# A change to a kernel

A Trainium2 kernel in raw Bass. Each change is traced through the code before it is run; then its result is given, and at the end why.

## The inputs

The reference program's inputs, by name, type and shape:

~~~text
x: float32 [16, 256, 32, 32]
L0_conv_Wp: float32 [768, 256]
L0_conv_bp: float32 [768]
L0_conv_Wo: float32 [256, 256]
L0_conv_bo: float32 [256]
L1_conv_norm_w: float32 [256]
L1_conv_norm_b: float32 [256]
L1_conv_qkv_w: float32 [768, 256]
L1_conv_proj_w: float32 [256, 256]
L1_conv_proj_b: float32 [256]
~~~

## The kernel

This version passes the check below. Parts that the changes do not touch are left out, as marked.

~~~python
import numpy as np
import concourse.bass as bass
import concourse.mybir as mybir
from contextlib import ExitStack
F32 = mybir.dt.float32
F32R = mybir.dt.float32r
ALU = mybir.AluOpType
ACT = mybir.ActivationFunctionType
AX = mybir.AxisListType
P = 128
B, C, HW = 16, 256, 32 * 32
HEADS, D = 4, 64
CC = C // P
JT = HW // P
HALF = 512
IT = HALF // P
# ... lines 17 to 19 left out
Q_SCALE = D ** -0.5
L1_SCALE = C ** -0.5
LEAD = 6
LAG = 2
PRO, BODY, LAST = "prologue", "body", "last"
LOOPS = B - 1
def heads(*hs):
    return [("H", h, c) for h in hs for c in range(2)]
L1_UNITS = [("L", 0, 1), ("L", 0, 0)]
REST_UNITS = [("H", 2, 1)] + heads(3)
NEXT_TILES = [(REST_UNITS[i // IT], i % IT) for i in range(LEAD)]
def tiles_of(units, gen):
    return [(u, it, gen) for u in units for it in range(IT)]
SCHEDULE = {
    PRO: (9 + LEAD, None,
        {0: "w0", 1: "w1", 2: "w2", 3: "K0", 4: "Q0", 5: "w3", 6: "w4", 7: "w5", 8: "Va", 9: "Vb", 14: "Q1", 16: "K1"},
# ... lines 36 to 48 stand in the diff
    units = {PRO: first_units, BODY: REST_UNITS + first_units + L1_UNITS, LAST: REST_UNITS + L1_UNITS}[kind]
    lead_in, gap, fill, stat, do = SCHEDULE[kind]
    real = tiles_of(units, 0)
    order = [None] * lead_in + real
# ... lines 53 to 62 left out
SLOTS = {k: make_slots(k) for k in (PRO, BODY, LAST)}
# ... lines 64 to 68 left out
def finished(slots, s):
    return [slots[k]["tile"][0] for k in value_slots(slots, s) if slots[k]["tile"][1] == IT - 1]
def ring_order(kind):
    out = []
    for sl in SLOTS[kind]:
# ... lines 74 to 87 stand in the diff
    u, it, _ = slots[k]["tile"]
    return [(u, 2 * it), (u, 2 * it + 1)]
def order_of(pick):
    return {k: pick(k) for k in (PRO, BODY, LAST)}
def done_fills(kind, skip=()):
# ... lines 93 to 96 left out
NO_HI = ("W0", "W1")
ORDER = {
    "ring_full": order_of(ring_order),
    "t_full": order_of(lambda k: per_slot(k, lambda sl, s: jts(sl, s) if sl[s]["tile"] else [])),
# ... lines 101 to 111 stand in the diff
    "acc_done": order_of(lambda k: per_slot(k, finished)),
    "split_hi": order_of(lambda k: tasks(k, ("x0", "x1", "y0", "y1", "VS", "O0", "O1a", "O1b", "h0", "h1"))),
    "split_lo": order_of(lambda k: tasks(k, ("x0", "x1", "y0", "y1", "O0", "O1a", "O1b", "h0", "h1"))),
    "v3_lo": order_of(lambda k: tasks(k, ("VS",))),
# ... lines 116 to 122 left out
class At:
    def __init__(self, kind, n):
        self.kind, self.n = kind, n
    def base(self, name):
        o = ORDER[name]
        if self.kind == PRO:
            return 0
        if self.kind == BODY:
            return self.n * len(o[BODY]) + len(o[PRO])
        return LOOPS * len(o[BODY]) + len(o[PRO]) - len([k for k in o[BODY] if k in NEXT_X])
    def back(self, name, key):
        before = [BODY] if self.kind == LAST else [PRO, BODY]
        found = {len(ORDER[name][k]) - ORDER[name][k].index(key) - 1 for k in before}
        assert len(found) == 1, (name, key, found)
        return found.pop()
    def of(self, name, key, previous=False):
# ... lines 139 to 145 stand in the diff
        if tile in ORDER[name][self.kind]:
            return self.of(name, tile)
        return self.of(name, (tile[0], tile[1], 1), previous=True)
    def of_unit(self, name, u):
        if (u, 0) in ORDER[name][self.kind]:
            return self.of(name, (u, 0))
        return self.of(name, (u, 1), previous=True)
    def ring_buffer(self, key):
        first = 0 if self.kind == PRO else len(ORDER["ring_full"][PRO])
        return (first + ORDER["ring_full"][self.kind].index(key)) % 2
def build_program(nc, x, Wp, bp, Wo, bo, norm_w, norm_b, qkv_w, proj_w, proj_b, out):
    x_t = x.rearrange("b (cc p) h w -> b cc p (h w)", p=P)
    out_t = out.rearrange("b (cc p) h w -> b cc p (h w)", p=P)
    ctx = ExitStack()
    with ctx:
        def sb(name, shape, dt=F32):
# ... lines 162 to 167 stand in the diff
        chan_lo = sb("chan_lo", [P, CC, HW], F32R)
        q_st = sb("q_st", [P, HEADS, HW], F32R)
# ... lines 170 to 176 stand in the diff
        og_hi = sb("og_hi", [P, CC, HW], F32R)
        og_lo = sb("og_lo", [P, CC, HW], F32R)
        v1_hi = sb("v1_hi", [P, JT, C], F32R)
        v1_lo = sb("v1_lo", [P, JT, C], F32R)
# ... lines 181 to 183 left out
        wo_lo = sb("wo_lo", [P, CC, C], F32R)
        a_hi = sb("a_hi", [P, CC, C], F32R)
        a_lo = sb("a_lo", [P, CC, C], F32R)
        b_hi = sb("b_hi", [P, CC, C], F32R)
# ... lines 188 to 199 stand in the diff
        varp = sb("varp", [P, CC])
        mhalf = sb("mhalf", [P, CC])
        rstd = sb("rstd", [P, CC])
        ga = sb("ga", [P, CC])
# ... lines 204 to 209 stand in the diff
        pj_t = probs[:, 5, 0:2 * C].rearrange("p (a c) -> p a c", c=C)
        rows = nc.dram_tensor("rden_rows", [2, HALF], F32, kind="Internal").ap()
        ring = [ctx.enter_context(nc.psum_tensor(f"ring{i}", [P, HW], F32)) for i in range(2)]
        tbank = [ctx.enter_context(nc.psum_tensor(f"tbank{i}", [P, HALF], F32)) for i in range(2)]
# ... lines 214 to 228 stand in the diff
        stored = sem("stored")
        wp_loaded, w_loaded, vec_loaded, const_made, bias_scaled = sem("wp_loaded"), sem("w_loaded"), sem("vec_loaded"), sem("const_made"), sem("bias_scaled")
        K_COPIES, Q_COPIES = 6, 3
        CHAIN = 3
        block = ctx.enter_context(nc.Block())
        def buf(unit, it):
            return unit[2] * IT + it
        def row_of(kind, u):
            if u[2] == 1:
                return rden_row[:, :]
            if u in (("H", 3, 0), ("H", 0, 0)):
# ... lines 240 to 248 stand in the diff
            return x_stage[:, :] if pair == 1 else o_f[:, 0, :]
        def stage_tasks(sl, kind, n):
            return [d for d in sl["do"] if not (final_pass(kind, n) and d in NEXT_X)]
        def attention_part(name):
            half = "ab".find(name[2:]) if name[2:] else None
            return int(name[1]), slice(0, HW) if half is None else slice(half * HALF, (half + 1) * HALF)
        def image_passes(kind, n):
            return 0 if kind == PRO else n if kind == BODY else LOOPS
# ... lines 257 to 261 left out
        def projections(kind, n):
            return 1 if kind == PRO else n + 2
        def sp_part(sp, kind, n):
# ... lines 265 to 268 left out
            def copy(dst, src, done):
                sp.dma_start(dst, src).then_inc(done, 16)
# ... lines 271 to 310 left out
            def spread_row(u, gen=0, reuse=None):
                sp.wait_ge(rden_unit, at.of("rden_unit", (u, gen)))
                row, cols = rows[u[2]].rearrange("(t p) -> p t", p=P), u[2] * IT
                sp.dma_start(row[:, 0:2], rden[:, cols:cols + 2], allow_slow_non_contiguous=True).then_inc(row_sent, 16)
                if reuse:
                    sp.wait_ge(S[reuse[0]], at.of(*reuse))
                sp.dma_start(row[:, 2:4], rden[:, cols + 2:cols + 4], allow_slow_non_contiguous=True).then_inc(row_sent, 16)
                sp.wait_ge(row_sent, 32 * at.of("rden_unit", (u, gen)))
                part = row_rows(u)
                sp.dma_start(row_of(kind, u)[part, :], rows[u[2]:u[2] + 1].to_broadcast([part.stop - part.start, HALF])
                             ).then_inc(row_back[u[2]], 16)
# ... lines 322 to 329 left out
            H21, H30, H31, H00, H01, H10, H11, H20 = REST_UNITS + heads(0, 1) + [("H", 2, 0)]
            if kind == PRO:
# ... lines 332 to 340 left out
                sp.wait_ge(split_lo, at.of("split_lo", "y0"))
# ... lines 342 to 345 left out
            elif kind == BODY:
# ... lines 347 to 354 left out
                duplicate_k(1)
                spread_row(H10, reuse=("ring_full", (H11, IT - 1, 0)))
                if another:
                    sp.wait_ge(split_lo, at.of("split_lo", "h1"))
# ... lines 359 to 378 stand in the diff
        def pe_part(pe, kind, n):
            at = At(kind, n)
            slots = SLOTS[kind]
            ring_keys = ORDER["ring_full"][kind]
            def products(dst, terms, start=True, stop=True):
                for i, (lhs, rhs) in enumerate(terms):
                    last = nc.tensor.matmul(dst, lhs, rhs, start=start and i == 0,
                                            stop=stop and i == len(terms) - 1)
                return last
            def take_ring(key):
                i = ring_keys.index(key)
                if i >= 2:
                    old, previous = ring_keys[i - 2], False
                elif kind == PRO:
                    return ring[at.ring_buffer(key)]
                else:
# ... lines 395 to 402 stand in the diff
            def scores(tile):
                (layer, h, c), it, gen = tile
                dst = take_ring(tile)
                q = slice((c * IT + it) * P, (c * IT + it + 1) * P)
                if layer == "H":
                    if c == 0 and it == 0 and h % 2 == 0:
                        pe.wait_ge(lo_done, at.of("lo_done", f"K{h // 2}"))
                        pe.wait_ge(k_dup[h // 2], projections(kind, n) * K_COPIES * 16)
                        pe.wait_ge(q_moved[h // 2], projections(kind, n) * Q_COPIES * 16)
# ... lines 412 to 415 left out
                else:
                    if tile[0] == L1_UNITS[0] and it == 0:
                        pe.wait_ge(lo_done, at.of("lo_done", "g1"))
# ... lines 419 to 423 left out
                last.then_inc(ring_full, 1)
            def by_channel(dst, w_hi, w_lo, a_h, a_l):
                for j in range(2):
                    cols = slice(j * HALF, (j + 1) * HALF)
# ... lines 428 to 437 left out
                return last
            def filler(name):
                dst = take_ring(name)
# ... lines 441 to 458 stand in the diff
                            (raw_l1[:, a, m * P:(m + 1) * P], raw_l1[:, 2 + a, :]) for a in range(2)])
                elif name == "w5":
                    pe.wait_ge(lo_done, at.of("lo_done", "w3"))
# ... lines 462 to 464 left out
                elif name[0] in "QK":
                    t, pair = "QK".index(name[0]), int(name[1])
                    if kind == PRO:
                        pe.wait_ge(lo_done, at.of("lo_done", "w1"))
                        pe.wait_ge(split_hi, at.of("split_hi", "x1"))
                        pe.wait_ge(split_lo, at.of("split_lo", "x1"))
                    elif name == "K0":
                        pe.wait_ge(split_hi, at.base("split_hi"))
                        pe.wait_ge(split_lo, at.base("split_lo"))
                    cols = slice(pair * P, (pair + 1) * P)
# ... lines 475 to 479 left out
                elif name[0] == "W":
                    pe.wait_ge(split_hi, at.of("split_hi", "O1b"))
                    pe.wait_ge(split_lo, at.of("split_lo", "O1b"))
                    cols = slice(int(name[1]) * P, (int(name[1]) + 1) * P)
                    last = by_channel(dst, [wo_hi[:, cc, cols] for cc in range(CC)],
                                      [wo_lo[:, cc, cols] for cc in range(CC)], og_hi, og_lo)
                elif name[0] == "g":
                    pe.wait_ge(split_hi, at.of("split_hi", "h1"))
                    pe.wait_ge(split_lo, at.of("split_lo", "h1"))
                    cols = slice(int(name[1]) * P, (int(name[1]) + 1) * P)
# ... lines 490 to 494 left out
                last.then_inc(ring_full, 1)
            def stat(name):
                if name == "bo":
                    pe.wait_ge(vec_loaded, 10 * 16)
                    pe.wait_ge(lo_done, at.of("lo_done", "w2"))
                    for m in range(CC):
                        last = products(acc[1][:, m:m + 1], [
                            (w[:, cc, m * P:(m + 1) * P].bitcast(F32), bias0[:, 2, cc:cc + 1])
                            for cc in range(CC) for w in (wo_hi, wo_lo)])
                    last.then_inc(stat_full, 1)
# ... lines 505 to 529 stand in the diff
                for u, jt in jts(slots, s):
                    i = ORDER["t_full"][kind].index((u, jt))
                    first, final = jt == 0, jt == JT - 1
                    if first:
                        k = order.index(u)
                        if u[0] == "L":
                            pe.wait_ge(acc_done, at.base("acc_done") + k)
                        elif kind != PRO and k < 2:
                            pe.wait_ge(acc_done, at.base("acc_done"))
                        elif k >= 2:
# ... lines 540 to 547 stand in the diff
                            pe.wait_ge(v3_lo, at.base("v3_lo"))
                        if u == L1_UNITS[0]:
                            pe.wait_ge(lo_done, at.of("lo_done", "vb"))
                    pe.wait_ge(thi_done, at.base("t_full") + i + 1)
                    hi, lo = pt_hi[:, jt % 4, :], pt_lo[:, jt % 4, :]
                    if u[0] == "H":
                        v = v_st[:, u[1], jt, :]
                        nc.tensor.matmul(acc[u[2]][:, :], v, hi, start=first, stop=False)
                        pe.wait_ge(tlo_done, at.base("t_full") + i + 1)
                        last = nc.tensor.matmul(acc[u[2]][:, :], v, lo, start=False, stop=final)
                    else:
# ... lines 559 to 562 left out
                        pe.wait_ge(tlo_done, at.base("t_full") + i + 1)
# ... lines 564 to 584 left out
        def act_part(act, kind, n):
            at = At(kind, n)
            slots = SLOTS[kind]
            def upper(dst, src, **kw):
                return nc.scalar.activation(dst, src, ACT.Identity, **kw)
            def exponent(tile):
                u, it, _ = tile
# ... lines 592 to 598 stand in the diff
                act.wait_ge(ring_full, at.of("ring_full", name))
                if name in ("w0", "w1"):
                    cc = int(name[1])
# ... lines 602 to 611 left out
                elif name[0] in "QK":
                    t, pair = "QK".index(name[0]), int(name[1])
                    dst = (q_st, k_hh)[t]
                    if kind == PRO:
                        if name == "K0":
                            act.wait_ge(vec_loaded, 10 * 16)
                            nc.scalar.activation(bias0[:, 0, :], bias0[:, 0, :], ACT.Copy,
                                                 scale=Q_SCALE).then_inc(bias_scaled, 1)
# ... lines 620 to 648 left out
            def task(name):
                if name[0] in "xy":
# ... lines 651 to 655 left out
                    upper(chan_hi[:, cc, :], stage_of(name)).then_inc(split_hi, 1)
                elif name == "VS":
                    if kind == BODY:
                        act.wait_ge(pv_done, at.of("pv_done", (("H", 3, 1), JT - 1)))
                    act.wait_ge(hi_done, at.of("hi_done", "Vb"))
                    upper(v_st[:, HEADS - 1, :, 0:D],
                          x_stage[:, 0:JT * D].rearrange("p (j d) -> p j d", d=D)).then_inc(split_hi, 1)
                elif name[0] == "O":
                    if name == "O0":
                        act.wait_ge(o_scaled, at.of("o_scaled", ("H", 1, 1)))
                        if kind == BODY:
                            act.wait_ge(ring_full, at.of("ring_full", (L1_UNITS[1], IT - 1, 0)))
                    else:
                        act.wait_ge(o_scaled, at.of("o_scaled", ("H", 3, "ab".index(name[2]))))
                    pair, cols = attention_part(name)
                    upper(og_hi[:, pair, cols], o_f[:, pair, cols]).then_inc(split_hi, 1)
                elif name in ("s0", "s1"):
                    m = int(name[1])
                    act.wait_ge(stat_taken, at.of("stat_taken", "G1"))
                    if m == 1:
                        act.wait_ge(stats_done, at.of("stats_done", "s0"))
                    nc.scalar.activation(o_f[:, 1, :], resid[:, m, :], ACT.Square, bias=ngm[:, m:m + 1],
# ... lines 678 to 687 stand in the diff
                    return
                act.wait_ge(pv_done, at.of("pv_done", (u, JT - 1)))
                if h == 0 and c == 0:
                    act.wait_ge(q_moved[0], projections(kind, n) * Q_COPIES * 16)
                if h == 2 and c == 0 and kind == BODY:
# ... lines 693 to 698 stand in the diff
                for u in [] if last_slot else done:
                    take_lower(u)
                if sl["tile"]:
                    for u, jt in jts(slots, s):
                        i = ORDER["t_full"][kind].index((u, jt))
                        act.wait_ge(t_full, at.base("t_full") + i + 1)
                        if i >= 4 or kind != PRO:
                            act.wait_ge(pv_done, at.base("t_full") + i + 1 - 4)
# ... lines 707 to 719 stand in the diff
            def lower(dst, src, hi, scale=None, bias=None):
                if scale is None and bias is None:
                    return nc.vector.tensor_tensor(dst, src, hi.bitcast(F32), ALU.subtract)
# ... lines 723 to 725 left out
            def fill_lo(name):
                src = ring[at.ring_buffer(name)]
                if name in NO_HI:
                    dve.wait_ge(ring_full, at.of("ring_full", name))
# ... lines 730 to 740 left out
                elif name == "w4":
                    last = lower(a_lo[:, :, :], src[:, 0:2 * C].rearrange("p (t c) -> p t c", t=2), a_hi[:, :, :],
                                 scale=L1_SCALE)
# ... lines 744 to 760 left out
                elif name[0] == "V":
                    half = "ab".index(name[1])
                    jt = slice(half * JT // 2, (half + 1) * JT // 2)
# ... lines 764 to 766 left out
                elif name[0] == "W":
                    m = int(name[1])
                    dve.wait_ge(resid_loaded, (image_passes(kind, n) + 1) * CC * 16)
                    last = nc.vector.scalar_tensor_tensor(resid[:, m, :], src[:, :], vecs[:, 0, m:m + 1],
# ... lines 771 to 774 left out
                else:
                    half = "ab".index(name[1])
                    jt = slice(half * JT // 2, (half + 1) * JT // 2)
# ... lines 778 to 784 stand in the diff
                elif name == "G1":
                    nc.vector.tensor_scalar(ngm[:, :], src[:, 0:CC], -1.0, None, ALU.mult).then_inc(stat_taken, 1)
                else:
                    nc.vector.tensor_scalar(varp[:, :], src[:, 0:CC], EPS, None, ALU.add).then_inc(stat_taken, 1)
            def task(name):
                if name == "VS":
# ... lines 791 to 831 stand in the diff
                for u in done if urgent else []:
                    take_result(u)
                if sl["stat"]:
                    take_stat(sl["stat"])
                if sl["tile"]:
                    for u, jt in jts(slots, s):
# ... lines 838 to 862 stand in the diff
                                   pattern=[[-GSIZE, P // GSIZE], [0, GSIZE]], channel_multiplier=1).then_inc(const_made, 1)
                pool.wait_ge(const_made, 4)
# ... lines 865 to 923 stand in the diff
            if gen == 1:
                units = [t[0] for t in (sl["tile"] for sl in SLOTS[at.kind]) if t and t[1] == 0]
                old = units[REST_UNITS.index(u) - 2]
                act.wait_ge(t_full, at.of("t_full", (old, JT - 1)))
# ... lines 928 to 930 left out
            if k >= 0:
                act.wait_ge(t_full, at.of("t_full", (units[k], JT - 1)))
            elif at.kind != PRO:
# ... lines 934 to 942 stand in the diff
            whole(sp, sp_part)
        @block.gpsimd
        def _(pool):
# ... lines 946 to 976 left out
~~~

## The check

Each version is built for the chip and then run in the instruction-level simulator with its race detector on. The run must end, and the outputs must be finite and agree with the reference within bounds. A version can fail by a data race, a semaphore race, a deadlock, NaN or inf, wrong values, a read of memory that it has not written, or a refusal by the build. The simulator fills memory that was never written with NaN and refuses most reads of bytes that still belong to an earlier tile. The race detector takes semaphore waits and drains, with what follows from them, as order. Queue order serves between TensorE's matmuls and transposes, except in the row-tile case below; on another engine it does not order a compute instruction's write after an earlier compute instruction's read, whatever the distance. It also counts as data races, when nothing orders them, two engines on one PSUM bank and 32-partition quadrant, reads included; two matmuls from different row tiles of one tiling mode into one bank and quadrant; and two Pool instructions in which different Q7 cores both read or both write the same 16 partitions, the cores being counted from each operand's start partition. A wait on an engine's compute instruction covers its earlier compute instructions. Most reads of SBUF or PSUM bytes last written under another tensor's name are refused, padding included.

## Change 1, to the kernel above

~~~diff
--- before.py
+++ after.py
@@ -36,13 +36,13 @@
         {10: "bo"},
         {0: ["x0", "x1"], 13: ["VS"], 20: ["y0"], 24: ["y1"], 33: ["O0"]}),
     BODY: (0, None,
-        {0: "K0", 1: "Q0", 7: "Va", 9: "Vb", 15: "W0", 16: "W1", 18: "Q1", 19: "K1", 22: "g0", 23: "g1", 26: "va", 30: "vb"},
-        {17: "G1", 19: "G2"},
-        {10: ["O1a"], 14: ["O1b"], 15: ["VS"], 17: ["s0"], 18: ["s1"], 19: ["m0", "h0"], 20: ["m1", "h1"], 34: ["y0"], 37: ["y1"], 38: ["O0"]}),
+        {0: "K0", 1: "Q0", 7: "Va", 9: "Vb", 16: "W0", 17: "W1", 18: "Q1", 19: "K1", 23: "g0", 24: "g1", 26: "va", 30: "vb"},
+        {18: "G1", 20: "G2"},
+        {11: ["O1a"], 14: ["VS"], 15: ["O1b"], 18: ["s0"], 19: ["s1"], 20: ["m0", "h0"], 21: ["m1", "h1"], 34: ["y0"], 37: ["y1"], 38: ["O0"]}),
     LAST: (0, (12, 14),
-        {14: "W0", 15: "W1", 18: "g0", 19: "g1", 20: "va", 22: "vb"},
-        {16: "G1", 17: "G2"},
-        {10: ["O1a"], 13: ["O1b"], 16: ["s0", "s1"], 17: ["m0", "m1", "h0", "h1"]}),
+        {15: "W0", 16: "W1", 18: "g0", 19: "g1", 20: "va", 22: "vb"},
+        {17: "G1", 18: "G2"},
+        {11: ["O1a"], 14: ["O1b"], 17: ["s0", "s1"], 18: ["m0", "m1", "h0", "h1"]}),
 }
 def make_slots(kind):
     first_units = heads(0, 1) + [("H", 2, 0)]
@@ -74,14 +74,23 @@
         out += [sl["fill"]] if sl["fill"] else []
         out += [sl["score"]] if sl["score"] else []
     return out
-def softmax_tile(kind, s):
+def softmax_tiles(kind, s):
     if s == 0:
-        return None if kind == PRO else (*NEXT_TILES[-1], 0)
-    return SLOTS[kind][s - 1]["score"]
+        return []
+    last = [SLOTS[kind][s]["score"]] if s == len(SLOTS[kind]) - 1 else []
+    return [t for t in [SLOTS[kind][s - 1]["score"]] + last if t]
+def norm_tiles(kind, s, late):
+    if late:
+        return [t for t in softmax_tiles(kind, s) if t[0][0] == "L" and t[1] == IT - 1]
+    return [t for t in softmax_tiles(kind, s - 1) if t[0][0] == "L" and t[1] != IT - 1] if s else []
+def rden_units(kind, s=None):
+    if s is None:
+        return [r for k in range(len(SLOTS[kind])) for r in rden_units(kind, k)]
+    return [(t[0], t[2]) for t in softmax_tiles(kind, s) if t[0][0] == "H" and t[1] == IT - 1]
 def softmax_order(kind):
-    return [t for t in (softmax_tile(kind, s) for s in range(len(SLOTS[kind]))) if t]
-def rden_units(kind):
-    return [(t[0], t[2]) for t in softmax_order(kind) if t[1] == IT - 1]
+    return [t for s in range(len(SLOTS[kind])) for t in softmax_tiles(kind, s)]
+def norm_order(kind):
+    return [t for s in range(len(SLOTS[kind])) for late in (False, True) for t in norm_tiles(kind, s, late)]
 def per_slot(kind, of):
     return [x for s in range(len(SLOTS[kind])) for x in of(SLOTS[kind], s)]
 def jts(slots, k):
@@ -101,11 +110,12 @@
     "pv_done": order_of(lambda k: per_slot(k, lambda sl, s: [j for v in value_slots(sl, s) for j in jts(sl, v)])),
     "max_done": order_of(softmax_order),
     "exp_done": order_of(softmax_order),
+    "rden_done": order_of(norm_order),
+    "norm_done": order_of(norm_order),
     "rden_unit": order_of(lambda k: rden_units(k)),
     "row_back0": order_of(lambda k: [r for r in rden_units(k) if r[0][2] == 0]),
     "row_back1": order_of(lambda k: [r for r in rden_units(k) if r[0][2] == 1]),
     "o_scaled": order_of(lambda k: [u for u in per_slot(k, finished) if u[0] == "H"]),
-    "part_done": order_of(lambda k: [(u, m) for u in per_slot(k, finished) if u[0] == "L" for m in range(CC)]),
     "hi_done": order_of(lambda k: done_fills(k, NO_HI)),
     "lo_done": order_of(done_fills),
     "acc_lower": order_of(lambda k: [u for u in per_slot(k, finished) if u[0] == "H"]),
@@ -139,7 +149,7 @@
         if previous:
             return self.base(name) - self.back(name, key)
         order = ORDER[name][self.kind]
-        if self.kind == BODY and isinstance(self.n, int):
+        if self.kind == BODY and isinstance(self.n, int) and self.n == LOOPS - 1:
             order = [k for k in order if k not in NEXT_X]
         return self.base(name) + order.index(key) + 1
     def of_tile(self, name, tile):
@@ -162,6 +172,9 @@
             return ctx.enter_context(nc.sbuf_tensor(name, shape, dt))
         def sem(name):
             return ctx.enter_context(nc.semaphore(name))
+        probs_at = (nc.sbuf_base + 31) // 32 * 32
+        probs = sb("probs", [P, 2 * IT, HW])
+        probs_word = nc.alloc_sbuf_tensor_at("probs_word", [P, 2 * IT, HW], F32R, offset=probs_at)
         x_stage = sb("x_stage", [P, HW])
         resid = sb("resid", [P, CC, HW])
         chan_hi = sb("chan_hi", [P, CC, HW], F32R)
@@ -170,7 +183,6 @@
         k_hh = sb("k_hh", [P, HEADS, HW], F32R)
         k_ll = sb("k_ll", [P, HEADS, HW], F32R)
         v_st = sb("v_st", [P, HEADS, JT, 2 * D], F32R)
-        probs = sb("probs", [P, 2 * IT, HW])
         pt_hi = sb("pt_hi", [P, 4, HALF], F32R)
         pt_lo = sb("pt_lo", [P, 4, HALF], F32R)
         o_f = sb("o_f", [P, CC, HW])
@@ -188,12 +200,13 @@
         b_lo = sb("b_lo", [P, CC, C], F32R)
         bias0 = sb("bias0", [P, 3, CC])
         vecs = sb("vecs", [P, 4, CC])
-        ident = sb("ident", [P, P])
         gmean = sb("gmean", [P, P])
+        ident_word = sb("ident_word", [P, P], F32R)
         negmax = sb("negmax", [P, 2 * IT])
         den = sb("den", [P, 2 * IT])
         rden = sb("rden", [P, 2 * IT])
         rden_row = sb("rden_row", [P, HALF])
+        ident = rden_row[:, 0:P]
         csum = sb("csum", [P, CC])
         ngm = sb("ngm", [P, CC])
         spread = sb("spread", [P, CC])
@@ -204,6 +217,9 @@
         gam = sb("gam", [P, CC])
         gb = sb("gb", [P, CC])
         raw_wp = probs[:, 0:2, :].rearrange("p a (b c) -> p (a b) c", c=C)
+        word_wp = probs_word[:, 0:2, :].rearrange("p a (b c) -> p (a b) c", c=C)
+        word_wo = probs_word[:, 2, 0:2 * C].rearrange("p (a c) -> p a c", c=C)
+        word_pj = probs_word[:, 2, 2 * C:4 * C].rearrange("p (a c) -> p a c", c=C)
         raw_wo = probs[:, 2, 0:2 * C].rearrange("p (a c) -> p a c", c=C)
         raw_pj = probs[:, 2, 2 * C:4 * C].rearrange("p (a c) -> p a c", c=C)
         raw_l1 = probs[:, 3:5, :].rearrange("p a (b c) -> p (a b) c", c=C)
@@ -214,15 +230,15 @@
         acc = [ctx.enter_context(nc.psum_tensor(f"acc{i}", [P, HALF], F32)) for i in range(2)]
         S = {name: sem(name) for name in ORDER}
         ring_full, t_full, pv_done = S["ring_full"], S["t_full"], S["pv_done"]
-        max_done, exp_done, rden_unit = S["max_done"], S["exp_done"], S["rden_unit"]
+        max_done, exp_done, rden_done = S["max_done"], S["exp_done"], S["rden_done"]
+        norm_done, rden_unit, o_scaled = S["norm_done"], S["rden_unit"], S["o_scaled"]
         row_back, row_sent = (S["row_back0"], S["row_back1"]), sem("row_sent")
-        o_scaled, part_done = S["o_scaled"], S["part_done"]
         hi_done, lo_done, acc_lower, acc_done = S["hi_done"], S["lo_done"], S["acc_lower"], S["acc_done"]
         split_hi, split_lo, v3_lo, h_done = S["split_hi"], S["split_lo"], S["v3_lo"], S["h_done"]
         stat_full, stat_taken = S["stat_full"], S["stat_taken"]
         stats_done, affine_done = S["stats_done"], S["affine_done"]
         thi_done, tlo_done = sem("thi_done"), sem("tlo_done")
-        chain = sem("chain")
+        chain, ident_made = sem("chain"), sem("ident_made")
         x_loaded, resid_loaded = sem("x_loaded"), sem("resid_loaded")
         k_dup = [sem("k_dup0"), sem("k_dup1")]
         q_moved = [sem("q_moved0"), sem("q_moved1")]
@@ -240,9 +256,9 @@
                 return resid[:, 0, 0:HALF] if kind == PRO else x_stage[:, HALF:HW]
             return q_st[:, 1, 0:HALF].bitcast(F32)
         def row_rows(u):
-            return slice(0, P) if u[0] == "L" else slice(D * (u[1] % 2), D * (u[1] % 2) + D)
+            return slice(D * (u[1] % 2), D * (u[1] % 2) + D)
         def final_pass(kind, n):
-            return kind == BODY and isinstance(n, int)
+            return kind == BODY and isinstance(n, int) and n == LOOPS - 1
         def stage_of(name):
             return o_f[:, 1, :] if name in ("x1", "h0") else x_stage[:, :]
         def lower_q(pair):
@@ -359,20 +375,16 @@
                     load_x(image, 0)
                 spread_row(H11, reuse=("o_scaled", H01))
                 spread_row(H20, reuse=("o_scaled", H10))
-                spread_row(L1_UNITS[0], reuse=("o_scaled", H11))
                 if another:
                     sp.wait_ge(split_lo, at.of("split_lo", "y0"))
                     load_x(image, 1)
-                spread_row(L1_UNITS[1], reuse=("o_scaled", H20))
                 store(L1_UNITS[0])
-                spread_row(H21, 1)
+                spread_row(H21, 1, reuse=("o_scaled", H11))
                 store(L1_UNITS[1])
             else:
                 spread_row(H30)
                 load_residual(B - 1)
                 spread_row(H31, reuse=("o_scaled", H21))
-                spread_row(L1_UNITS[0], reuse=("o_scaled", H31))
-                spread_row(L1_UNITS[1])
                 store(L1_UNITS[0])
                 store(L1_UNITS[1])
                 sp.wait_ge(stored, (B * 4 + 1) * 16)
@@ -395,8 +407,6 @@
                     old, previous = ORDER["ring_full"][BODY][i - 2], True
                 if isinstance(old, str):
                     pe.wait_ge(lo_done, at.of("lo_done", old))
-                elif previous and old[:2] == NEXT_TILES[-1]:
-                    pe.wait_ge(exp_done, at.of("exp_done", (*old[:2], 0)))
                 else:
                     pe.wait_ge(exp_done, at.of("exp_done", old, previous))
                 return ring[at.ring_buffer(key)]
@@ -441,18 +451,19 @@
                 if name in ("w0", "w1"):
                     if name == "w0":
                         pe.wait_ge(wp_loaded, 6 * 16)
+                        pe.wait_ge(ident_made, 1)
                         pe.wait_ge(const_made, 5)
                     cc = int(name[1])
                     for t in range(6):
-                        last = nc.tensor.transpose(dst[:, t * P:(t + 1) * P], raw_wp[:, t, cc * P:(cc + 1) * P], ident[:, :])
+                        last = nc.tensor.transpose(dst[:, t * P:(t + 1) * P].bitcast(F32R), word_wp[:, t, cc * P:(cc + 1) * P], ident_word[:, :])
                 elif name in ("w2", "w3"):
                     if name == "w2":
                         pe.wait_ge(w_loaded, 3 * 16)
-                    raw = raw_wo if name == "w2" else raw_pj
+                    raw = word_wo if name == "w2" else word_pj
                     for cc in range(CC):
                         for a in range(2):
-                            last = nc.tensor.transpose(dst[:, cc * C + a * P:cc * C + (a + 1) * P],
-                                                       raw[:, a, cc * P:(cc + 1) * P], ident[:, :])
+                            last = nc.tensor.transpose(dst[:, cc * C + a * P:cc * C + (a + 1) * P].bitcast(F32R),
+                                                       raw[:, a, cc * P:(cc + 1) * P], ident_word[:, :])
                 elif name == "w4":
                     for m in range(CC):
                         last = products(dst[:, m * C:(m + 1) * C], [
@@ -505,25 +516,26 @@
                     return
                 if name == "G1":
                     pe.wait_ge(lo_done, at.of("lo_done", "W1"))
-                    pe.wait_ge(acc_done, at.of("acc_done", ("H", 3, 1)))
+                    pe.wait_ge(acc_done, at.of("acc_done", ("H", 0, 0) if kind == BODY else ("H", 3, 0)))
                     moving = csum[:, :]
                 else:
-                    if kind == BODY:
-                        pe.wait_ge(acc_done, at.of("acc_done", ("H", 0, 0)))
                     pe.wait_ge(stats_done, at.of("stats_done", "s1"))
                     moving = spread[:, :]
-                products(acc[1 if name == "G1" else 0][:, 0:CC], [(gmean[:, :], moving)]).then_inc(stat_full, 1)
+                products(acc[0][:, 0:CC], [(gmean[:, :], moving)]).then_inc(stat_full, 1)
             def transposes(s):
                 u, it, _ = slots[s]["tile"]
                 if it == 0:
-                    pe.wait_ge(exp_done, at.of_tile("exp_done", (u, IT - 1, 0)))
+                    if u[0] == "L":
+                        pe.wait_ge(norm_done, at.of("norm_done", (u, IT - 1, 0)))
+                    else:
+                        pe.wait_ge(exp_done, at.of_tile("exp_done", (u, IT - 1, 0)))
                 for u, jt in jts(slots, s):
                     i = ORDER["t_full"][kind].index((u, jt))
                     if i >= 2 or kind != PRO:
                         pe.wait_ge(tlo_done, at.base("t_full") + i - 1)
                     for q in range(IT):
-                        last = nc.tensor.transpose(tbank[jt % 2][:, q * P:(q + 1) * P],
-                                                   probs[:, buf(u, q), jt * P:(jt + 1) * P], ident[:, :])
+                        last = nc.tensor.transpose(tbank[jt % 2][:, q * P:(q + 1) * P].bitcast(F32R),
+                                                   probs_word[:, buf(u, q), jt * P:(jt + 1) * P], ident_word[:, :])
                     last.then_inc(t_full, 1)
             def values(s):
                 order = ORDER["acc_done"][kind]
@@ -540,8 +552,8 @@
                             pe.wait_ge(acc_done, at.base("acc_done") + k - 1)
                         if u == ("H", 0, 0):
                             pe.wait_ge(lo_done, at.of("lo_done", "Vb"))
-                        if u == ("H", 0, 1):
-                            pe.wait_ge(stat_taken, at.of("stat_taken", "G1" if kind == BODY else "bo"))
+                        if u == ("H", 0, 1) and kind == PRO:
+                            pe.wait_ge(stat_taken, at.of("stat_taken", "bo"))
                         if u == ("H", 1, 0) and kind == BODY or u == L1_UNITS[0] and kind == LAST:
                             pe.wait_ge(stat_taken, at.of("stat_taken", "G2"))
                         if u == ("H", 3, 0):
@@ -592,7 +604,7 @@
                 act.wait_ge(max_done, at.of("max_done", tile))
                 free_probs(act, at, tile)
                 b = buf(u, it)
-                nc.scalar.activation(probs[:, b, :], ring[ring_of(at, tile)][:, :], ACT.Exp, bias=negmax[:, b:b + 1],
+                nc.scalar.activation(probs[:, b, :], ring[at.ring_buffer(tile)][:, :], ACT.Exp, bias=negmax[:, b:b + 1],
                                      accum_out=den[:, b:b + 1]).then_inc(exp_done, 1)
             def fill_hi(name):
                 src = ring[at.ring_buffer(name)]
@@ -678,10 +690,12 @@
                                          accum_out=spread[:, m:m + 1]).then_inc(stats_done, 1)
                 elif name in ("h0", "h1"):
                     cc = int(name[1])
-                    act.wait_ge(h_done, at.of("h_done", f"m{cc}"))
-                    if kind == BODY and cc == 0:
-                        act.wait_ge(ring_full, at.of("ring_full", "K1"))
-                    upper(chan_hi[:, cc, :], stage_of(name)).then_inc(split_hi, 1)
+                    if cc == 0:
+                        act.wait_ge(affine_done, at.of("affine_done", "affine"))
+                        if kind == BODY:
+                            act.wait_ge(ring_full, at.of("ring_full", "K1"))
+                    upper(chan_hi[:, cc, :], resid[:, cc, :], bias=gb[:, cc:cc + 1],
+                          scale=ga[:, cc:cc + 1]).then_inc(split_hi, 1)
             def take_lower(u):
                 layer, h, c = u
                 if layer == "L":
@@ -693,6 +707,9 @@
                     act.wait_ge(split_lo, at.of("split_lo", "h1"))
                 nc.scalar.activation(o_f[D * (h % 2):D * (h % 2) + D, h // 2, c * HALF:(c + 1) * HALF],
                                      acc[c][D:2 * D, :], ACT.Identity).then_inc(acc_lower, 1)
+            if kind == PRO:
+                act.wait_ge(const_made, 3)
+                upper(ident_word[:, :], ident).then_inc(ident_made, 1)
             for s, sl in enumerate(slots):
                 done = finished(slots, s)
                 last_slot = s == len(slots) - 1
@@ -707,13 +724,14 @@
                         upper(pt_hi[:, jt % 4, :], tbank[jt % 2][:, :]).then_inc(thi_done, 1)
                 for u in done if last_slot else []:
                     take_lower(u)
-                tile = softmax_tile(kind, s)
-                if tile:
+                for tile in softmax_tiles(kind, s)[:1]:
                     exponent(tile)
                 if sl["fill"] and sl["fill"] not in NO_HI:
                     fill_hi(sl["fill"])
                 for name in stage_tasks(sl, kind, n):
                     task(name)
+                for tile in softmax_tiles(kind, s)[1:]:
+                    exponent(tile)
         def dve_part(dve, kind, n):
             at = At(kind, n)
             slots = SLOTS[kind]
@@ -778,7 +796,7 @@
                     last = lower(v1_lo[:, jt, :], src[:, :].rearrange("p (j c) -> p j c", c=C), v1_hi[:, jt, :])
                 last.then_inc(lo_done, 1)
             def take_stat(name):
-                src = acc[0 if name == "G2" else 1]
+                src = acc[1 if name == "bo" else 0]
                 dve.wait_ge(stat_full, at.of("stat_full", name))
                 if name == "bo":
                     nc.vector.tensor_tensor(vecs[:, 0, :], src[:, 0:CC], vecs[:, 0, :], ALU.add).then_inc(stat_taken, 1)
@@ -791,41 +809,38 @@
                     dve.wait_ge(split_hi, at.of("split_hi", "VS"))
                     stage = x_stage[:, 0:JT * D].rearrange("p (j d) -> p j d", d=D)
                     lower(v_st[:, HEADS - 1, :, D:2 * D], stage, v_st[:, HEADS - 1, :, 0:D]).then_inc(v3_lo, 1)
-                elif name in ("m0", "m1"):
-                    cc = int(name[1])
-                    if cc == 1:
-                        if kind == BODY:
-                            dve.wait_ge(q_moved[1], projections(kind, n) * Q_COPIES * 16)
-                    else:
-                        dve.wait_ge(affine_done, at.of("affine_done", "affine"))
-                    nc.vector.tensor_scalar(stage_of(f"h{cc}"), resid[:, cc, :], ga[:, cc:cc + 1], gb[:, cc:cc + 1],
-                                            ALU.mult, ALU.add).then_inc(h_done, 1)
             def take_result(u):
                 layer, h, c = u
                 cols = slice(c * HALF, (c + 1) * HALF)
                 if layer == "H":
-                    dve.wait_ge(row_back[c], 16 * at.of_unit(f"row_back{c}", u))
                     dve.wait_ge(acc_lower, at.of("acc_lower", u))
                     rows = slice(D * (h % 2), D * (h % 2) + D)
                     o = o_f[rows, h // 2, cols]
                     nc.vector.tensor_tensor(o, acc[c][0:D, :], o, ALU.add).then_inc(acc_done, 1)
                 else:
-                    dve.wait_ge(row_back[c], 16 * at.of_unit(f"row_back{c}", u))
                     dve.wait_ge(pv_done, at.of("pv_done", (u, JT - 1)))
                     for m in range(CC):
-                        nc.vector.tensor_tensor(acc[m][:, :], acc[m][:, :], row_of(kind, u), ALU.mult).then_inc(part_done, 1)
-                    for m in range(CC):
-                        dve.wait_ge(part_done, at.of("part_done", (u, m)))
                         last = nc.vector.scalar_tensor_tensor(resid[:, m, cols], acc[m][:, :], vecs[:, 3, m:m + 1],
                                                               resid[:, m, cols], ALU.add, ALU.add)
                     last.then_inc(acc_done, 1)
+            def maximum(tile):
+                b = buf(*tile[:2])
+                dve.wait_ge(ring_full, at.of("ring_full", tile))
+                nc.vector.tensor_reduce(negmax[:, b:b + 1], ring[at.ring_buffer(tile)][:, :], axis=AX.X, op=ALU.max,
+                                        negate=True).then_inc(max_done, 1)
+            def reciprocal(tile):
+                b = buf(*tile[:2])
+                dve.wait_ge(exp_done, at.of("exp_done", tile))
+                if tile[1] == 0:
+                    name = f"row_back{tile[0][2]}"
+                    rows_before = [r for r in ORDER[name][kind] if r[1] == 0]
+                    dve.wait_ge(S[name], 16 * at.of(name, rows_before[-1]))
+                nc.vector.reciprocal(rden[:, b:b + 1], den[:, b:b + 1]).then_inc(rden_done, 1)
             for s, sl in enumerate(slots):
-                tile = softmax_tile(kind, s)
-                if tile:
-                    b = buf(*tile[:2])
-                    dve.wait_ge(ring_full, ring_value(at, tile))
-                    nc.vector.tensor_reduce(negmax[:, b:b + 1], ring[ring_of(at, tile)][:, :], axis=AX.X, op=ALU.max,
-                                            negate=True).then_inc(max_done, 1)
+                for tile in softmax_tiles(kind, s)[:1]:
+                    maximum(tile)
+                for tile in norm_tiles(kind, s, False):
+                    reciprocal(tile)
                 done = finished(slots, s)
                 urgent = s + 1 < len(slots) and any(
                     slots[v]["tile"][0][0] == "L" for v in value_slots(slots, s + 1)) or ("H", 3, 1) in done
@@ -838,25 +853,30 @@
                         i = ORDER["t_full"][kind].index((u, jt))
                         dve.wait_ge(thi_done, at.base("t_full") + i + 1)
                         lower(pt_lo[:, jt % 4, :], tbank[jt % 2][:, :], pt_hi[:, jt % 4, :]).then_inc(tlo_done, 1)
+                for tile in softmax_tiles(kind, s)[1:]:
+                    maximum(tile)
                 for u in [] if urgent else done:
                     take_result(u)
                 if sl["fill"]:
                     fill_lo(sl["fill"])
                 for name in stage_tasks(sl, kind, n):
                     task(name)
-                tile = softmax_tile(kind, s)
-                if tile and tile[1] == IT - 1:
-                    cols = slice(buf(tile[0], 0), buf(tile[0], 0) + IT)
-                    dve.wait_ge(exp_done, at.of("exp_done", tile))
+                for tile in norm_tiles(kind, s, True):
+                    reciprocal(tile)
+                for u, gen in rden_units(kind, s):
+                    cols = slice(buf(u, 0), buf(u, 0) + IT)
+                    dve.wait_ge(exp_done, at.of("exp_done", (u, IT - 1, gen)))
+                    if kind != PRO or u not in (("H", 0, 0), ("H", 0, 1)):
+                        dve.wait_ge(row_back[u[2]], 16 * (at.of(f"row_back{u[2]}", (u, gen)) - 1))
                     nc.vector.reciprocal(rden[:, cols], den[:, cols]).then_inc(rden_unit, 1)
         def pool_part(pool, kind, n):
             at = At(kind, n)
             slots = SLOTS[kind]
             if kind == PRO:
-                pool.memset(ident[:, :], 0.0).then_inc(const_made, 1)
+                pool.memset(ident, 0.0).then_inc(const_made, 1)
                 pool.memset(gmean[:, :], 1.0 / (GSIZE * HW)).then_inc(const_made, 1)
                 pool.wait_ge(const_made, 2)
-                pool.affine_select(out=ident[:, :], in_=ident[:, :], compare_op=ALU.not_equal, fill=1.0, base=0,
+                pool.affine_select(out=ident, in_=ident, compare_op=ALU.not_equal, fill=1.0, base=0,
                                    pattern=[[-1, P]], channel_multiplier=1).then_inc(const_made, 1)
                 g = gmean[:, :].rearrange("p (g c) -> p g c", c=GSIZE)
                 pool.affine_select(out=g, in_=g, compare_op=ALU.is_ge, fill=0.0, base=0,
@@ -865,59 +885,70 @@
                 pool.affine_select(out=g, in_=g, compare_op=ALU.is_ge, fill=0.0, base=GSIZE - 1,
                                    pattern=[[GSIZE, P // GSIZE], [0, GSIZE]], channel_multiplier=-1).then_inc(const_made, 1)
             behind = (split_lo, at.base("split_lo")) if kind != PRO else None
-            halves = False
+            halves = kind != PRO and {BODY: False, LAST: False}[kind]
+            def full_width():
+                nonlocal halves
+                if halves:
+                    pool.wait_ge(*behind)
+                halves = False
             for s, sl in enumerate(slots):
+                for tile in norm_tiles(kind, s, False) + norm_tiles(kind, s, True):
+                    full_width()
+                    b = buf(*tile[:2])
+                    pool.wait_ge(rden_done, at.of("rden_done", tile))
+                    pool.tensor_tensor(probs[:, b, :], probs[:, b, :], rden[:, b:b + 1].to_broadcast([P, HW]), ALU.mult).then_inc(norm_done, 1)
+                    behind = (norm_done, at.of("norm_done", tile))
+                if sl["stat"] == "G2":
+                    steps = [(rstd, varp, mhalf, ALU.pow), (ga, rstd, vecs[:, 1, :], ALU.mult),
+                             (gam, ngm, ga, ALU.mult), (gb, vecs[:, 2, :], gam, ALU.add)]
+                    full_width()
+                    pool.wait_ge(stat_taken, at.of("stat_taken", "G2"))
+                    for i, (dst, a, b, op) in enumerate(steps):
+                        if i:
+                            pool.wait_ge(chain, image_passes(kind, n) * CHAIN + i)
+                        pool.tensor_tensor(dst[:, :], a[:, :], b[:, :], op).then_inc(
+                            chain if i < CHAIN else affine_done, 1)
+                    behind = (affine_done, at.of("affine_done", "affine"))
+                for name in stage_tasks(sl, kind, n):
+                    if name in ("m0", "m1"):
+                        cc = int(name[1])
+                        full_width()
+                        if cc == 0:
+                            pool.wait_ge(affine_done, at.of("affine_done", "affine"))
+                        elif kind == BODY:
+                            pool.wait_ge(q_moved[1], projections(kind, n) * Q_COPIES * 16)
+                        pool.tensor_scalar(stage_of(f"h{cc}"), resid[:, cc, :], ga[:, cc:cc + 1], gb[:, cc:cc + 1],
+                                           ALU.mult, ALU.add).then_inc(h_done, 1)
+                        behind = (h_done, at.of("h_done", name))
+                    elif name[0] in "xyOh":
+                        if name[0] == "O":
+                            cc, cols = attention_part(name)
+                            hi, lo, src = og_hi, og_lo, o_f[:, cc, cols]
+                        else:
+                            cc, cols = int(name[1]), slice(0, HW)
+                            hi, lo, src = chan_hi, chan_lo, stage_of(name)
+                        full_width()
+                        pool.wait_ge(split_hi, at.of("split_hi", name))
+                        if name[0] == "h":
+                            pool.wait_ge(h_done, at.of("h_done", f"m{cc}"))
+                        pool.tensor_tensor(lo[:, cc, cols], src, hi[:, cc, cols].bitcast(F32),
+                                           ALU.subtract).then_inc(split_lo, 1)
+                        behind = (split_lo, at.of("split_lo", name))
                 for u in finished(slots, s):
                     if u[0] == "H":
                         part = row_rows(u)
                         o = o_f[part, u[1] // 2, u[2] * HALF:(u[2] + 1) * HALF]
                         if behind:
                             pool.wait_ge(*behind)
-                        if kind != PRO and s < 6:
-                            pool.wait_ge(o_scaled, at.base("o_scaled"))
+                        pool.wait_ge(row_back[u[2]], 16 * at.of_unit(f"row_back{u[2]}", u))
                         pool.wait_ge(acc_done, at.of("acc_done", u))
                         pool.tensor_tensor(o, o, row_of(kind, u)[part, :], ALU.mult).then_inc(o_scaled, 1)
                         behind, halves = (o_scaled, at.of("o_scaled", u)), True
-                if sl["stat"] == "G2":
-                    steps = [(rstd, varp, mhalf, ALU.pow), (ga, rstd, vecs[:, 1, :], ALU.mult),
-                             (gam, ngm, ga, ALU.mult), (gb, vecs[:, 2, :], gam, ALU.add)]
-                    if halves:
-                        pool.wait_ge(*behind)
-                    pool.wait_ge(stat_taken, at.of("stat_taken", "G2"))
-                    behind, halves = (affine_done, at.of("affine_done", "affine")), False
-                    for i, (dst, a, b, op) in enumerate(steps):
-                        if i:
-                            pool.wait_ge(chain, image_passes(kind, n) * CHAIN + i)
-                        pool.tensor_tensor(dst[:, :], a[:, :], b[:, :], op).then_inc(
-                            chain if i < CHAIN else affine_done, 1)
-                for name in stage_tasks(sl, kind, n):
-                    if name[0] in "xyOh":
-                        if name[0] == "O":
-                            cc, cols = attention_part(name)
-                            hi, lo, src = og_hi, og_lo, o_f[:, cc, cols]
-                        else:
-                            cc, cols = int(name[1]), slice(0, HW)
-                            hi, lo, src = chan_hi, chan_lo, stage_of(name)
-                        if halves:
-                            pool.wait_ge(*behind)
-                        pool.wait_ge(split_hi, at.of("split_hi", name))
-                        behind, halves = (split_lo, at.of("split_lo", name)), False
-                        pool.tensor_tensor(lo[:, cc, cols], src, hi[:, cc, cols].bitcast(F32),
-                                           ALU.subtract).then_inc(split_lo, 1)
         def ring_back(at, key):
             before = [BODY] if at.kind == LAST else [PRO, BODY]
             found = {len(ORDER["ring_full"][k]) - ORDER["ring_full"][k].index(key) - 1
                      for k in before if key in ORDER["ring_full"][k]}
             return min(found)
-        def ring_value(at, tile):
-            if tile in ORDER["ring_full"][at.kind]:
-                return at.of("ring_full", tile)
-            return at.of("ring_full", (tile[0], tile[1], 1), previous=True)
-        def ring_of(at, tile):
-            if tile in ORDER["ring_full"][at.kind]:
-                return at.ring_buffer(tile)
-            first = 0 if at.kind == PRO else len(ORDER["ring_full"][PRO])
-            return (first - 1 - at.back("ring_full", (tile[0], tile[1], 1))) % 2
         def free_probs(act, at, tile):
             done = ORDER["t_full"][at.kind]
             u, it, gen = tile
@@ -934,9 +965,8 @@
                 act.wait_ge(t_full, at.base("t_full") + (k + 1) * JT)
         def whole(engine, part):
             part(engine, PRO, 0)
-            with engine.Fori(0, LOOPS - 1) as n:
+            for n in range(LOOPS):
                 part(engine, BODY, n)
-            part(engine, BODY, LOOPS - 1)
             part(engine, LAST, B - 1)
         @block.sync
         def _(sp):
~~~

### Trace

1. Diff in order.
- SCHEDULE: BODY and LAST move W, G1, G2, O1a, O1b, s, m, h; BODY also moves g and puts VS before O1b.
- `softmax_tiles` replaces `softmax_tile`: slot 0 gets none, the last slot takes its own score too. `norm_tiles`, `rden_done` and `norm_done` are new; `part_done` goes.
- `At.of` and `final_pass`: the test becomes n == LOOPS - 1.
- Memory: `probs` moves to the front. `probs_word` (F32R, same shape) is placed at `probs_at`. `ident` becomes `rden_row[:, 0:P]`; `ident_word` F32R is new, as are `word_wp`, `word_wo`, `word_pj` and sem `ident_made`.
- SP: the spread_row calls for L units go.
- PE: transposes read `word_*`, `probs_word` and `ident_word`, and write PSUM bitcast to F32R. G1 moves to acc[0].
- ACT: h tasks compute from resid; `ident_word` is made at the start.
- DVE: m tasks leave, L rows are no longer multiplied, and reciprocals are added.
- Pool: normalises L tiles and takes the m tasks and the row_back wait.
- `whole`: a Python loop replaces Fori.

2. Loop unrolling. For n = 0..13 `of` uses the full order, for n = 14 it drops NEXT_X. LAST's base is LOOPS*len(BODY)+len(PRO) less NEXT_X, which matches exactly one reduced pass. The counts agree.

3. BODY slots. With 10 units of 4 tiles there are 40 slots, and slot s scores tile s+6. H20 holds tiles 28-31, softmax in slots 23-26. L01 (tiles 32-35) is scored at 26-29, softmax 27-30. L00 is scored at 30-33, softmax 31-34. The gen 1 tiles are scored at 34-39; the last one's softmax runs in slot 39 itself, its second element. This is why slot 0 has none. Producer and consumers all read the same function, so the order is consistent.

4. Does the new normalisation deadlock? L01 it 0..2 get the reciprocal at slots 28, 29, 30, and it 3 late in slot 30. `norm_order` lists False before True in each slot; Pool's concatenation does the same. DVE's it 0 waits for row_back1 of the last gen 0 row, H11. SP sends that row after o_scaled H01 (value end slot 21) and rden_unit H11 (slot 22). L00 at slot 32 waits for row_back0 of H20, sent after o_scaled H10 (slot 25). Both spreads stand before `sp.wait_ge(split_lo, at.of("split_lo", "y0"))` on SP, so no cycle. PE transposes L01 from slot 32, after Pool's norm of slot 30.

5. Is `rden` overwritten while read? L01 uses columns 4..7. The next write there is H21 gen 1 in slot 38, after exp_done of its it 3. That exp is behind `free_probs`, which waits for t_full of L01, and those transposes wait for `norm_done`. The Pool read is ordered. For an H row, `row_back ... - 1` orders SP's read of the preceding row before the new reciprocal.

6. `ident` in `rden_row`. Pool writes it by memset and affine_select; the third const_made increment is the ident select, since Pool's third increment covers its earlier ones. ACT waits for 3 and copies to `ident_word`, then increments `ident_made`; PE waits for it at w0. The first row DMA into rden_row, for H01, follows scores that follow w0. This closes, and `ident_word` is written and read under its own name.

7. G1 in acc[0]. In BODY at slot 18 it waits for acc_done of H00, whose values finish at slot 17. H10's first value is at slot 22 and waits for stat_taken G2. G2 needs stats_done s1, which follows stat_taken G1. Ordered in BODY. For LAST, the slot maker's gap lines are left out, so the distance there is not counted.

8. The m and h tasks. Pool takes m0 at slot 20 after affine_done, then h0's low half waits for split_hi h0 and for h_done m0. ACT writes chan_hi from resid after affine_done and ring_full K1. K1 is filled at slot 19, so no cycle. m0 writes o_f[:, 1], last written by s1, which G2 and affine_done cover.

9. VS before O1b. VS at slot 14 waits for pv_done of H31 (tiles 8-11, values to slot 13). O1b at 15 waits for o_scaled H31. The split_hi order is built from the same table. It holds.

10. Space: `ident` leaves 512 B and `ident_word` takes 512 B, with `probs_word` on top of `probs`. Growth is nil if the placed tensor is not counted; how `alloc_sbuf_tensor_at` accounts is not printed. The offset is the base rounded up to 32, and 8*1024*4 = 32768 B in both tensors, so the bytes coincide.

11. Operand legality. A transpose writes the input dtype uncast according to the Trainium skill's PSUM page; here F32R in, F32R out by bitcast, 4 bytes. Identity and data are both F32R. ACT and DVE read tbank through the same tensor name. Nothing illegal shows.

12. Who writes `probs_word`, under that name, before its first read? At w0, PE executes `nc.tensor.transpose(dst[...].bitcast(F32R), word_wp[:, t, ...], ident_word[:, :])`, and `word_wp` is a view of `probs_word`. The diff adds no write to any `word_*` name anywhere. The load lines on SP are left out but unchanged, and the `word_*` names did not exist earlier, so they cannot write through them; the remaining view of those bytes is `raw_wp = probs[:, 0:2, :]`. Every printed writer names `probs`: ACT's `nc.scalar.activation(probs[:, b, :], ...)` and Pool's `pool.tensor_tensor(probs[:, b, :], ...)`.

13. Does that matter? The check refuses most reads of bytes last written under another tensor's name. Unlike the `.bitcast` used on PSUM, which keeps the tensor, `probs_word` is a second tensor with its own name over the same bytes. The w0 transpose reads bytes last written as `probs`. The same holds at w2, w3 and each tile transpose in `transposes`, which reads `probs_word[:, buf(u, q), ...]` after exp wrote `probs`. No semaphore changes ownership of the bytes.

14. Weighing. The schedule, rden, row and accumulator accesses traced close where printed. The name crossing is met at the first PE instruction, on every schedule, before any later race or value matter. A refusal of the overlapping placement at build is possible, but no printed rule supports it. The forecast is a refused read at the w0 transpose of `word_wp`.

Verdict before the run: it reads memory that it has not written, or goes out of bounds (chance of passing: 27 in 100).

### Result

The version deadlocked.

~~~text
DeadlockException: Deadlock detected!
simulate(): machine quiescent with 15 timeline(s) still parked — deadlock:
  Core 0: ACT waits for PE, PE waits for ACT.
  Core 0: ACT is stuck at I-9701 (Activation, kernel.py:601): ring_full (Sem100) is 826 and must be >= 827. PE I-35740 (Matmult, kernel.py:397) would add 1, but comes 12 instructions after I-35728, where PE is stuck; 1
~~~

## Trying a fix

ACT is stuck in `upper`, waiting for `ring_full` 827. Counted from the tables, PRO gives 38 and BODY 15 * 52 = 780, so `LAST` starts at 818. Its six scores, `W0` and `W1` bring 826, and 827 is `g0`. PE is stuck 12 instructions before that increment, likely the start of `g0`'s matmuls; the message is cut there. PE's `filler` waits for `split_hi` of `h1` before `g0`. The change moved `h0` and `h1` from slot 17 to 18 but left `g0` at 18, and ACT runs `fill_hi` before `task`: each waits for the other. BODY keeps `h1` at 21 and `g0` at 23. `g0` needs a slot after 18. Moving `h0` back to 17 would put it before `G2` on Pool, so the four fills should move.

~~~diff
--- before.py
+++ after.py
@@ -41,5 +41,5 @@
         {11: ["O1a"], 14: ["VS"], 15: ["O1b"], 18: ["s0"], 19: ["s1"], 20: ["m0", "h0"], 21: ["m1", "h1"], 34: ["y0"], 37: ["y1"], 38: ["O0"]}),
     LAST: (0, (12, 14),
-        {15: "W0", 16: "W1", 18: "g0", 19: "g1", 20: "va", 22: "vb"},
+        {15: "W0", 16: "W1", 19: "g0", 20: "g1", 21: "va", 22: "vb"},
         {17: "G1", 18: "G2"},
         {11: ["O1a"], 14: ["O1b"], 17: ["s0", "s1"], 18: ["m0", "m1", "h0", "h1"]}),
~~~

ACT now issues `h0` and `h1` in slot 18, before `fill_hi` of `g0` in 19. The gap likely puts the first L score in slot 20; there `g1` precedes it in `ring_order`, so its `lo_done` wait can be met. Order and buffers are derived from the table, and counts and space stay. A race in the last pass, or wrong values that the deadlock hid, remain possible. That the run reached `LAST` speaks for the rest. Chance of passing: 68 in 100.

The patched version passed the check.

The patched version passed, so the slot clash was the fault; it was not run on a chip. The patch cures it and gives up no printed part of the change. "the four fills should move" is false: `g0`, `g1` and `va` move, and `vb` stays at 22. That the L scores start in slot 20 rested on the left-out slot maker.

## Why change 1 failed

The rule comes from the printed code: ACT's slot loop runs `fill_hi(sl["fill"])` before `task(name)`, so an ACT task that feeds a fill which ACT also drains needs an earlier slot than that fill. `W0` and `W1` are in `NO_HI`, and ACT does not drain them. Before the change LAST had `h1` at 17 and `g0` at 18, and that one slot protected it. A chip would hang too: the Trainium skill's TensorE page calls ScalarE's queue strict FIFO, and its page on hangs lists unsatisfiable semaphore waits. Not run on a chip.

The trace in hindsight. Step 8 went wrong. It tested the h tasks only against `ring_full` K1 in BODY, where h1 is at slot 21 and g0 at 23, and never took LAST. Step 7 also left LAST uncounted. The new LAST table has g0 and h1 both at 18, and the printed ACT loop puts the fill before the task. Writing out ACT's slot 18 against the wait for `split_hi` of h1 in PE's g filler would have shown the cycle.

Steps 13 and 14 are false as a forecast; step 12's list of the printed writers stands. They took `probs_word` as another tensor whose bytes would be refused at w0. The run passed w0 and every BODY pass and stopped at g0 in LAST, and the patched version keeps the same reads without refusal. The quoted rule refuses most reads, and these transposes' reads of `probs_word` were not refused; the printed text does not say which reads it spares.

To carry over. When a slot schedule is shifted, check every pass kind separately. For each fill, confirm that the engine that drains it issues those of its own tasks that feed it in an earlier slot, or earlier in the same slot's printed order.
